# A change to a kernel

A Trainium2 kernel in Tile for eight cores. Each change is traced through the code before it is run; then its result is given, and at the end why.

## The inputs

From the reference program:

~~~python
kernel_name = 'mk_adj_ffn_d1_adj_r2_6ab273'
~~~

The reference program's inputs, by name, type and shape, before any split over the cores:

~~~text
x: bfloat16 [1354, 256]
adj: bfloat16 [1354, 1354]
L0_gnn_Wq: bfloat16 [256, 256]
L0_gnn_bq: bfloat16 [256]
L0_gnn_Wk: bfloat16 [256, 256]
L0_gnn_bk: bfloat16 [256]
L0_gnn_Wv: bfloat16 [256, 256]
L0_gnn_bv: bfloat16 [256]
L0_ffn_router_w: bfloat16 [256, 8]
L0_ffn_w1: bfloat16 [8, 256, 1024]
L0_ffn_b1: bfloat16 [8, 1024]
L0_ffn_w2: bfloat16 [8, 1024, 256]
L0_ffn_b2: bfloat16 [8, 256]
L0_ffn_gamma: bfloat16 [8, 256]
L0_ffn_beta: bfloat16 [8, 256]
~~~

## The kernel

This version passes the check below.

~~~python
import concourse.bass as bass
from concourse import mybir
from concourse.replica_groups import get_cc_xor_peer_info
AF = mybir.ActivationFunctionType
OP = mybir.AluOpType
AX = mybir.AxisListType
BF = mybir.dt.bfloat16
F32 = mybir.dt.float32
U32 = mybir.dt.uint32
ET = mybir.EngineType
N, D, F, E = 1354, 256, 1024, 8
NT = 11
TC = 170
HB = 85
C = 64
def input_shard_spec():
    return {}
def kernel(tc, ins, outs):
    nc = tc.nc
    with tc.sbuf_pool(name="sb", bufs=1) as sb, tc.psum_pool(name="ps", bufs=1) as ps:
        with tc.manual_schedule(engines={ET.PE, ET.DVE, ET.Activation, ET.Pool, ET.SP}):
            res, every = body(tc, nc, ins, sb, ps)
        gather(tc, nc, res, every, outs[0])
def gather(tc, nc, res, every, out):
    for h in range(2):
        nc.sync.dma_start(out=out[h * HB:(h + 1) * HB, :], in_=res[h][:])
    dup = 8 * TC - N
    with tc.collective(replica_groups=[list(range(8))], shared_outs=[t[:] for t in every], sems=2) as cc:
        for arm in tc.SwitchCoreId([ET.Pool], n=256):
            rank = arm.logical % 8
            if rank:
                to = get_cc_xor_peer_info(arm.logical, rank, node_id_4=arm.node_id_4)
                for h in range(2):
                    cc.remote_dma(every[h][:, rank - 1, :], res[h][:], remote_sem=cc.sems[h],
                                  pid=to.peer_pid, routing_id=to.peer_routing_id, dma_engine_mask=to.peer_dma_mask)
            else:
                inc = sum(get_cc_xor_peer_info(arm.logical + r, r, node_id_4=arm.node_id_4).peer_dma_mask.bit_count()
                          for r in range(1, 8))
                cc.wait_entry_barrier(synchronizes=[])
                for h in range(2):
                    cc.wait_inc(cc.sems[h], inc, acquire=[every[h][:]])
    rows = out[TC:7 * TC, :].rearrange("(r h p) d -> h p r d", h=2, p=HB)
    nc.sync.dma_start(out=rows[0], in_=every[0][:, :6, :])
    nc.scalar.dma_start(out=out[7 * TC:N - HB, :], in_=every[0][dup:, 6, :])
    nc.sync.dma_start(out=rows[1], in_=every[1][:, :6, :])
    nc.scalar.dma_start(out=out[N - HB:, :], in_=every[1][:, 6, :])
def body(tc, nc, ins, sb, ps):
    V, S, G, T = nc.vector, nc.scalar, nc.gpsimd, nc.tensor
    def st(shape, dt=F32, name=None, bufs=1):
        return sb.tile(shape, dt, name=name, tag=name, bufs=bufs)
    nbuf = {"A": 2, "B": 4, "C": 1, "D": 1}
    def pt(tag, dt=F32):
        w = 512 if dt == F32 else 1024
        return ps.tile([128, w], dt, name="ps_" + tag + ("f" if dt == F32 else "h"), tag=tag, bufs=nbuf[tag])
    x_sb = st([128, NT, D], BF, "x_sb")
    adj = st([HB, 2, N], BF, "adj")
    xo = st([HB, 2, D], BF, "xo")
    wq = st([128, 2, D], BF, "wq")
    wk = st([128, 2, D], BF, "wk")
    wv = st([128, 2, D], BF, "wv")
    ones = st([128, 512], BF, "ones")
    V.memset(ones[:], 1.0)
    V.memset(x_sb[64:128, NT - 1, :], 0.0)
    idf = st([128, 128], F32, "idf")
    G.memset(idf[:], 0.0)
    G.affine_select(out=idf[:], in_=idf[:], compare_op=OP.not_equal, fill=1.0, base=0,
                    pattern=[[-1, 128]], channel_multiplier=1)
    def ldx(a, b):
        nc.sync.dma_start(out=x_sb[:, a:b, :], in_=ins["x"][a * 128:b * 128, :].rearrange("(t p) d -> p t d", p=128))
    pid = nc.scalar.partition_id()
    start = nc.s_assert_within(pid * TC - (pid // 7) * (8 * TC - N), 0, N - TC,
                               skip_runtime_bounds_check_because="pid is in range(8)")
    S.dma_start(out=xo[:], in_=ins["x"][bass.ds(start, TC), :].rearrange("(h p) d -> p h d", p=HB))
    S.dma_start(out=adj[:], in_=ins["adj"][bass.ds(start, TC), :].rearrange("(h p) j -> p h j", p=HB))
    S.preload_act_table_set("natural_log_exp_and_others")
    ldx(0, 2)
    nc.sync.dma_start(out=wk[:], in_=ins["L0_gnn_Wk"].rearrange("(t p) d -> p t d", p=128))
    ldx(2, 5)
    nc.sync.dma_start(out=wq[:], in_=ins["L0_gnn_Wq"].rearrange("(t p) d -> p t d", p=128))
    ldx(5, 8)
    ldx(8, 10)
    nc.sync.dma_start(out=x_sb[:N - 1280, 10, :], in_=ins["x"][1280:N, :])
    rw = st([128, 2, E], BF, "rw")
    nc.sync.dma_start(out=rw[:], in_=ins["L0_ffn_router_w"].rearrange("(t p) e -> p t e", p=128))
    rows = st([64, 128], BF, "rows")
    nc.sync.dma_start(out=rows[:], in_=ins["L0_ffn_b1"].rearrange("e (t p) -> (e t) p", p=128))
    nc.sync.dma_start(out=wv[:], in_=ins["L0_gnn_Wv"].rearrange("(t p) d -> p t d", p=128))
    w1, w2 = [], []
    for e in range(E):
        w1.append(st([128, 2, F], BF, f"w1_{e}"))
        w2.append(st([128, 8, D], BF, f"w2_{e}"))
        nc.sync.dma_start(out=w1[e][:], in_=ins["L0_ffn_w1"][e].rearrange("(t p) f -> p t f", p=128))
        nc.sync.dma_start(out=w2[e][:], in_=ins["L0_ffn_w2"][e].rearrange("(t p) d -> p t d", p=128))
    epa = st([128, 1], F32, "epa")
    V.memset(epa[:], 1e-5)
    epb = st([128, 1], F32, "epb")
    V.memset(epb[:], 1e-6)
    onf = st([128, 128], F32, "onf")
    G.memset(onf[:], 1.0)
    idb = st([128, 128], BF, "idb")
    V.tensor_copy(out=idb[:], in_=idf[:])
    id2 = st([HB, HB], BF, "id2")
    V.tensor_scalar(out=id2[:], in0=idf[:HB, :HB], scalar1=2.0, scalar2=None, op0=OP.mult)
    bqc = st([128, 2], BF, "bqc")
    G.dma_start(out=bqc[:], in_=ins["L0_gnn_bq"].rearrange("(t p) -> p t", p=128))
    bvc = st([128, 2], BF, "bvc")
    G.dma_start(out=bvc[:], in_=ins["L0_gnn_bv"].rearrange("(t p) -> p t", p=128))
    bv = st([1, D], BF, "bv")
    G.dma_start(out=bv[:], in_=ins["L0_gnn_bv"].rearrange("(o d) -> o d", o=1))
    wb = [pt("D")]
    def W(n, cols=512):
        for _ in range(n):
            T.matmul(out=wb[0][:, :cols], lhsT=ones[:, :128], rhs=ones[:, :cols], start=True, stop=True,
                     skip_group_check=True)
    def rstd(o, var, eps):
        S.activation(out=o, in_=var, func=AF.Ln, bias=eps)
        S.activation(out=o, in_=o, func=AF.Exp, scale=-0.5)
    class LN:
        def __init__(self, src, n, parts, name):
            self.src, self.n, self.parts = src, n, parts
            self.bs = st([parts, n, 6], F32, name + "_bs")
            self.mv = st([parts, n, 2], F32, name + "_mv")
            self.rs = st([parts, n], F32, name + "_rs")
            self.nm = st([parts, n], F32, name + "_nm")
        def stat(self, *idx):
            for i in idx:
                V.bn_stats(out=self.bs[:, i, :], in_=self.src[:, i, :])
        def aggr(self):
            for i in range(self.n):
                V.bn_aggr(out=self.mv[:, i, :], in_=self.bs[:, i, :])
        def stats(self):
            self.stat(*range(self.n))
            self.aggr()
        def rstd(self):
            rstd(self.rs[:], self.mv[:, :, 1], epa[:self.parts, :])
        def nmr(self):
            G.tensor_tensor(out=self.nm[:], in0=self.mv[:, :, 0], in1=self.rs[:], op=OP.mult)
            G.tensor_scalar(out=self.nm[:], in0=self.nm[:], scalar1=-1.0, scalar2=None, op0=OP.mult)
        def norm(self, eng, out, i):
            if eng == "A":
                S.activation(out=out, in_=self.src[:, i, :], func=AF.Identity, bias=self.nm[:, i:i + 1],
                             scale=self.rs[:, i:i + 1])
            else:
                (V if eng == "V" else G).tensor_scalar(out=out, in0=self.src[:, i, :], scalar1=self.mv[:, i, 0:1],
                                                       scalar2=self.rs[:, i:i + 1], op0=OP.subtract, op1=OP.mult)
    xnT = st([128, 2, N], BF, "xnT")
    lgs = [LN(x_sb[:, 0:4, :], 4, 128, "ln0"), LN(x_sb[:, 4:8, :], 4, 128, "ln1"), LN(x_sb[:, 8:11, :], 3, 128, "ln2")]
    lg0, lg1, lg2 = lgs
    lgo = LN(xo, 2, HB, "lno")
    xno = st([HB, 2, D], BF, "xno")
    xnoT = st([128, 2, TC], BF, "xnoT")
    dg = [st([128, 128], BF, f"dg{t}") for t in range(NT)]
    def rsj(t):
        return lgs[t // 4].rs[:, t % 4:t % 4 + 1]
    def diag(t, eng):
        if eng == "A":
            S.activation(out=dg[t][:], in_=idb[:], func=AF.Copy, scale=rsj(t))
        else:
            (V if eng == "V" else G).tensor_scalar(out=dg[t][:], in0=idb[:], scalar1=rsj(t), scalar2=None, op0=OP.mult)
    def rows_of(t):
        return min(128, N - t * 128)
    def tr(a, n):
        p = pt("A")
        for i in range(n):
            m = rows_of(a + i)
            for dt in range(2):
                T.matmul(out=p[:, dt * 256 + i * 128:dt * 256 + i * 128 + m],
                         lhsT=x_sb[:m, a + i, dt * 128:(dt + 1) * 128], rhs=dg[a + i][:m, :m], start=True, stop=True)
        return p
    def ev(p, a, n, eng):
        m = min((a + n) * 128, N) - a * 128
        o = xnT[:, :, a * 128:a * 128 + m]
        i = p[:].rearrange("p (t j) -> p t j", t=2)[:, :, :m]
        V.tensor_copy(out=o, in_=i) if eng == "V" else S.copy(out=o, in_=i)
    def nmean(w, name):
        sm = st([128, 2], F32, name + "_s")
        jk = st([128, 2, D], BF, name + "_j")
        nm = st([128, 2], BF, name)
        for t in range(2):
            S.activation(out=jk[:, t, :], in_=w[:, t, :], func=AF.Copy, accum_out=sm[:, t:t + 1])
        S.mul(out=nm[:], in_=sm[:], mul=-1.0 / D)
        return nm
    W(8)
    nmk = nmean(wk, "nmk")
    lg0.stat(0, 1, 2)
    lgo.stats()
    lg0.stat(3)
    lg0.aggr()
    lgo.rstd()
    lg0.rstd()
    gm = st([128, 2, D], BF, "gm")
    pg = pt("C")
    for dt in range(2):
        for ot in range(2):
            l = wq[:, ot, dt * 128:(dt + 1) * 128]
            T.matmul(out=pg[:, dt * D:(dt + 1) * D], lhsT=l, rhs=wk[:, ot, :], start=(ot == 0), stop=False)
            T.matmul(out=pg[:, dt * D:(dt + 1) * D], lhsT=l, rhs=nmk[:, ot:ot + 1].to_broadcast([128, D]),
                     start=False, stop=(ot == 1))
    W(2)
    for h in range(2):
        lgo.norm("V", xno[:, h, :], h)
    S.mul(out=gm[:], in_=pg[:].rearrange("p (t d) -> p t d", t=2), mul=1.0 / 16)
    lg1.stat(0)
    p = pt("B", BF)
    for h in range(2):
        for dt in range(2):
            T.transpose(out=p[:, dt * 256 + h * 86:dt * 256 + h * 86 + HB],
                        in_=xno[:, h, dt * 128:(dt + 1) * 128], identity=idb[:HB, :HB])
    diag(0, "V")
    diag(1, "V")
    diag(2, "A")
    diag(3, "A")
    p0 = tr(0, 2)
    for h in range(2):
        V.tensor_copy(out=xnoT[:, :, h * HB:(h + 1) * HB],
                      in_=p[:, :512].rearrange("p (t i) -> p t i", t=2)[:, :, h * 86:h * 86 + HB])
    ev(p0, 0, 2, "A")
    pc = pt("B")
    for dt in range(2):
        for ot in range(2):
            o = pc[:, 16 + dt:17 + dt]
            T.matmul(out=o, lhsT=wk[:, ot, dt * 128:(dt + 1) * 128], rhs=bqc[:, ot:ot + 1], start=(ot == 0), stop=False)
            T.matmul(out=o, lhsT=nmk[:, ot:ot + 1].to_broadcast([128, 128]), rhs=bqc[:, ot:ot + 1], start=False,
                     stop=(ot == 1))
    W(2)
    p1 = tr(2, 2)
    ev(p1, 2, 2, "A")
    tT = st([128, 2, TC], BF, "tT")
    ptt = [pt("C"), pt("B")]
    for dt2 in range(2):
        for dt in range(2):
            T.matmul(out=ptt[dt2][:, :TC], lhsT=gm[:, dt, dt2 * 128:(dt2 + 1) * 128],
                     rhs=xnoT[:, dt, :], start=(dt == 0), stop=(dt == 1))
    for dt in range(2):
        T.matmul(out=pc[:, 0:E], lhsT=ones[:, :128], rhs=rw[:, dt, :], start=(dt == 0), stop=(dt == 1))
    T.matmul(out=pc[:, 64:128], lhsT=rows[:], rhs=idb[:64, :64], start=True, stop=True)
    kb = st([128, 2], F32, "kb")
    V.tensor_scalar(out=kb[:], in0=pc[:, 16:18], scalar1=1.0 / 16, scalar2=None, op0=OP.mult)
    lg1.stat(1)
    for dt in range(2):
        V.tensor_scalar(out=tT[:, dt, :], in0=ptt[dt][:, :TC], scalar1=kb[:, dt:dt + 1], scalar2=None, op0=OP.add)
    lg1.stat(2, 3)
    lg1.aggr()
    lg1.rstd()
    diag(4, "A")
    diag(5, "A")
    diag(6, "G")
    diag(7, "G")
    lg2.stats()
    rwc = st([128, 2, E], F32, "rwc")
    rwp = st([128, 2, 2, E], BF, "rwp")
    for dt in range(2):
        V.scalar_tensor_tensor(out=rwc[:, dt, :], in0=pc[:, 0:E], scalar=-1.0 / D, in1=rw[:, dt, :],
                               op0=OP.mult, op1=OP.add)
    bcol = st([128, 64], F32, "bcol")
    groups = [(0, 512), (512, 1024), (1024, N)]
    sc = {}
    mxs = st([HB, 2, 3], F32, "mxs")
    nmx = st([HB, 2], F32, "nmx")
    def sadj(h, b, tag="B"):
        j0, j1 = groups[b]
        p = sc[h, b] = pt(tag)
        T.matmul(out=p[:HB, :j1 - j0], lhsT=id2[:], rhs=adj[:, h, j0:j1], start=True, stop=False)
    def scores(h, b):
        j0, j1 = groups[b]
        for dt in range(2):
            T.matmul(out=sc[h, b][:HB, :j1 - j0], lhsT=tT[:, dt, h * HB:(h + 1) * HB], rhs=xnT[:, dt, j0:j1],
                     start=False, stop=(dt == 1))
    def smax(h, b):
        j0, j1 = groups[b]
        V.tensor_reduce(out=mxs[:, h, b:b + 1], in_=sc[h, b][:HB, :j1 - j0], axis=AX.X, op=OP.max)
    def neg(h):
        V.tensor_reduce(out=nmx[:, h:h + 1], in_=mxs[:, h, :], axis=AX.X, op=OP.max, negate=True)
    sadj(0, 0)
    scores(0, 0)
    sadj(1, 0)
    scores(1, 0)
    p2 = tr(4, 2)
    p3 = tr(6, 2)
    sadj(0, 1)
    smax(0, 0)
    smax(1, 0)
    ev(p2, 4, 2, "A")
    ev(p3, 6, 2, "A")
    S.copy(out=bcol[:], in_=pc[:, 64:128])
    lg2.rstd()
    diag(8, "A")
    diag(9, "G")
    diag(10, "G")
    p4 = tr(8, 2)
    scores(0, 1)
    sadj(1, 1)
    scores(1, 1)
    ev(p4, 8, 2, "A")
    p5 = tr(10, 1)
    ev(p5, 10, 1, "A")
    smax(0, 1)
    smax(1, 1)
    sadj(0, 2, "D")
    sadj(1, 2, "C")
    scores(0, 2)
    scores(1, 2)
    smax(0, 2)
    neg(0)
    smax(1, 2)
    neg(1)
    nmv = nmean(wv, "nmv")
    G.tensor_copy(out=rwp[:, :, 0, :], in_=rwc[:])
    G.tensor_tensor(out=rwp[:, :, 1, :], in0=rwc[:], in1=rwp[:, :, 0, :], op=OP.subtract)
    b1r = st([128, E, 128], BF, "b1r")
    G.memset(b1r[:], 0.0)
    G.dma_start(out=b1r[0:4, :, :], in_=ins["L0_ffn_b1"][:, :F // 2].rearrange("e (t p) -> t e p", p=128))
    gam = st([E, D], BF, "gam")
    G.dma_start(out=gam[:], in_=ins["L0_ffn_gamma"][:, :])
    rows2 = st([16, 128], BF, "rows2")
    G.dma_start(out=rows2[:], in_=ins["L0_ffn_b2"].rearrange("e (t p) -> (e t) p", p=128))
    bet = st([E, D], BF, "bet")
    G.dma_start(out=bet[:], in_=ins["L0_ffn_beta"][:, :])
    eq = st([128, 4, 128], BF, "eq")
    G.affine_select(out=eq[:], in_=ones[:, :].rearrange("p (q r) -> p q r", q=4), compare_op=OP.is_ge, fill=0.0,
                    base=0, pattern=[[128, 4], [1, 128]], channel_multiplier=-C)
    G.affine_select(out=eq[:], in_=eq[:], compare_op=OP.is_ge, fill=0.0, base=C - 1,
                    pattern=[[-128, 4], [-1, 128]], channel_multiplier=C)
    tri = st([HB, HB], BF, "tri")
    G.affine_select(out=tri[:], in_=ones[:HB, :HB], compare_op=OP.is_ge, fill=0.0, base=0,
                    pattern=[[1, HB]], channel_multiplier=-1)
    ioe = st([HB, E], F32, "ioe")
    G.iota(ioe[:], pattern=[[1, E]], base=0, channel_multiplier=0, allow_small_or_imprecise_dtypes=True)
    iot = st([HB, C, E], BF, "iot")
    G.iota(iot[:], pattern=[[1, C], [0, E]], base=1, channel_multiplier=0, allow_small_or_imprecise_dtypes=True)
    every = [st([HB, 7, D], BF, f"every{h}") for h in range(2)]
    for t in every:
        G.memset(t[:], 0.0)
    pw = pt("A", BF)
    for dt in range(2):
        for h in range(2):
            T.transpose(out=pw[:, dt * 256 + h * 86:dt * 256 + h * 86 + HB],
                        in_=xo[:, h, dt * 128:(dt + 1) * 128], identity=idb[:HB, :HB])
    pvt = pt("A")
    for dt in range(2):
        for ot in range(2):
            o = pvt[:, dt * D + ot * 128:dt * D + (ot + 1) * 128]
            T.matmul(out=o, lhsT=wv[:, ot, dt * 128:(dt + 1) * 128], rhs=idb[:], start=True, stop=False)
            T.matmul(out=o, lhsT=nmv[:, ot:ot + 1].to_broadcast([128, 128]), rhs=idb[:], start=False, stop=True)
    xoT = st([128, 2, 172], BF, "xoT")
    S.copy(out=xoT[:], in_=pw[:, :512].rearrange("p (t i) -> p t i", t=2)[:, :, :172])
    wvT = st([128, 2, D], BF, "wvT")
    S.copy(out=wvT[:], in_=pvt[:].rearrange("p (t d) -> p t d", t=2))
    pv = pt("A")
    for dt in range(2):
        for ot in range(2):
            for k in range(2):
                o = pv[:, dt * E:(dt + 1) * E]
                T.matmul(out=o, lhsT=wv[:, ot, dt * 128:(dt + 1) * 128], rhs=rwp[:, ot, k, :],
                         start=(ot == 0 and k == 0), stop=False, skip_group_check=True)
                T.matmul(out=o, lhsT=nmv[:, ot:ot + 1].to_broadcast([128, 128]), rhs=rwp[:, ot, k, :],
                         start=False, stop=(ot == 1 and k == 1), skip_group_check=True)
    for h in range(2):
        for dt in range(2):
            for k in range(2):
                o = pv[:HB, 256 + h * E:256 + (h + 1) * E]
                T.matmul(out=o, lhsT=bvc[:, dt:dt + 1].to_broadcast([128, HB]), rhs=rwp[:, dt, k, :],
                         start=(dt == 0 and k == 0), stop=False, skip_group_check=True)
                T.matmul(out=o, lhsT=xoT[:, dt, h * 86:h * 86 + HB], rhs=rwp[:, dt, k, :],
                         start=False, stop=(dt == 1 and k == 1), skip_group_check=True)
    pvs = st([128, 2, 2 * E], F32, "pvs")
    S.copy(out=pvs[:, 0, :], in_=pv[:, 0:2 * E])
    S.copy(out=pvs[:HB, 1, :], in_=pv[:HB, 256:256 + 2 * E])
    wvr = st([128, 2, 2, E], BF, "wvr")
    wvp = pvs[:, 0, :].rearrange("p (t e) -> p t e", t=2)
    G.tensor_copy(out=wvr[:, :, 0, :], in_=wvp)
    G.tensor_tensor(out=wvr[:, :, 1, :], in0=wvp, in1=wvr[:, :, 0, :], op=OP.subtract)
    P = st([HB, 2, N], BF, "P")
    PT = st([128, NT, TC], BF, "PT")
    rsum = st([HB, 2, 3], F32, "rsum")
    for h, b in ((0, 0), (0, 1), (1, 0), (1, 1), (0, 2), (1, 2)):
        j0, j1 = groups[b]
        S.activation(out=P[:, h, j0:j1], in_=sc[h, b][:HB, :j1 - j0], func=AF.Exp, bias=nmx[:, h:h + 1],
                     accum_out=rsum[:, h, b:b + 1])
    pu = []
    prev = None
    def uacc(ts):
        for t in ts:
            m = rows_of(t)
            for dt in range(2):
                T.matmul(out=pu[dt][:, :TC], lhsT=x_sb[:m, t, dt * 128:(dt + 1) * 128], rhs=PT[:m, t, :],
                         start=(t == 0), stop=(t == NT - 1))
    for ts in ((0, 1), (2, 3), (4, 5), (6, 7), (8, 9), (10,)):
        p = pt("A", BF)
        for h in range(2):
            for i, t in enumerate(ts):
                m = rows_of(t)
                T.transpose(out=p[:m, i * 256 + h * 86:i * 256 + h * 86 + HB], in_=P[:, h, t * 128:t * 128 + m],
                            identity=idb[:HB, :HB])
        for i, t in enumerate(ts):
            m = rows_of(t)
            V.tensor_scalar(out=PT[:m, t, :].rearrange("p (h i) -> p h i", h=2),
                            in0=p[:m, i * 256:i * 256 + 172].rearrange("p (h i) -> p h i", h=2)[:, :, :HB],
                            scalar1=rsj(t)[:m], scalar2=None, op0=OP.mult)
        if prev is None:
            pu += [pt("B"), pt("B")]
        else:
            uacc(prev)
        prev = ts
    acc = pt("D")
    for h in range(2):
        T.matmul(out=acc[:HB, h * D:(h + 1) * D], lhsT=ones[0:1, :HB], rhs=bv[:], start=(h == 0), stop=False,
                 skip_group_check=True)
        T.matmul(out=acc[:HB, h * D:(h + 1) * D], lhsT=idb[:HB, :HB], rhs=xo[:, h, :], start=False, stop=False,
                 skip_group_check=True)
    uacc(prev)
    wb[0] = pt("A")
    rsi = st([HB, 2], F32, "rsi")
    V.tensor_reduce(out=rsi[:], in_=rsum[:], axis=AX.X, op=OP.add)
    V.reciprocal(out=rsi[:], in_=rsi[:])
    uT = st([128, 2, TC], BF, "uT")
    V.tensor_copy(out=uT[:, 0, :], in_=pu[0][:, :TC])
    S.copy(out=uT[:, 1, :], in_=pu[1][:, :TC])
    pla, px = pt("B"), pt("B")
    for h in range(2):
        for dt in range(2):
            for k in range(2):
                T.matmul(out=pla[:HB, h * E:(h + 1) * E], lhsT=uT[:, dt, h * HB:(h + 1) * HB],
                         rhs=wvr[:, dt, k, :], start=(dt == 0 and k == 0), stop=(dt == 1 and k == 1),
                         skip_group_check=True)
    for h in range(2):
        for dt in range(2):
            T.matmul(out=px[:HB, h * D:(h + 1) * D], lhsT=uT[:, dt, h * HB:(h + 1) * HB], rhs=wvT[:, dt, :],
                     start=(dt == 0), stop=(dt == 1))
    at = st([HB, 2, D], BF, "at")
    pl = st([HB, 2 * E], F32, "pl")
    for h in range(2):
        V.scalar_tensor_tensor(out=pl[:, h * E:(h + 1) * E], in0=pla[:HB, h * E:(h + 1) * E], scalar=rsi[:, h:h + 1],
                               in1=pvs[:HB, 1, h * E:(h + 1) * E], op0=OP.mult, op1=OP.add)
        S.activation(out=at[:, h, :], in_=px[:HB, h * D:(h + 1) * D], func=AF.Copy, scale=rsi[:, h:h + 1])
        T.matmul(out=acc[:HB, h * D:(h + 1) * D], lhsT=idb[:HB, :HB], rhs=at[:, h, :],
                 start=False, stop=(h == 1), skip_group_check=True)
    x1 = acc[:HB, :].rearrange("p (h d) -> p h d", h=2)
    lx = LN(x1, 2, HB, "lx")
    v8 = st([HB, 2, 8], F32, "v8")
    i8 = st([HB, 2, 8], U32, "i8")
    for h in range(2):
        V.max(out=v8[:, h, :], in_=pl[:HB, h * E:(h + 1) * E])
    for h in range(2):
        V.max_index(out=i8[:, h, :], in_max=v8[:, h, :], in_values=pl[:HB, h * E:(h + 1) * E])
    mk = st([HB, 2, 2, E], BF, "mk")
    V.tensor_tensor(out=mk[:], in0=ioe[:].unsqueeze(1).unsqueeze(1).to_broadcast([HB, 2, 2, E]),
                    in1=i8[:, :, 0:2].rearrange("p h k -> p k h").unsqueeze(3).to_broadcast([HB, 2, 2, E]),
                    op=OP.is_equal)
    ms = st([HB, 2, E], BF, "ms")
    V.tensor_tensor(out=ms[:], in0=mk[:, 0], in1=mk[:, 1], op=OP.add)
    lx.stats()
    lx.rstd()
    W(1)
    pp = pt("A")
    T.matmul(out=pp[:HB, 0:E], lhsT=tri[:], rhs=ms[:, 0, :], start=True, stop=True)
    T.matmul(out=pp[:HB, E:2 * E], lhsT=tri[:], rhs=ms[:, 1, :], start=True, stop=False)
    T.matmul(out=pp[:HB, E:2 * E], lhsT=ones[:HB, :HB], rhs=ms[:, 0, :], start=False, stop=True)
    W(3)
    pm = st([HB, 2, E], BF, "pm")
    V.tensor_tensor(out=pm[:], in0=pp[:HB, :2 * E].rearrange("p (h e) -> p h e", h=2), in1=ms[:], op=OP.mult)
    sel = st([HB, 2, C, E], BF, "sel")
    def mksel(h):
        V.tensor_tensor(out=sel[:, h], in0=iot[:], in1=pm[:, h, :].unsqueeze(1).to_broadcast([HB, C, E]),
                        op=OP.is_equal)
    mksel(0)
    V.scalar_tensor_tensor(out=lx.nm[:], in0=lx.mv[:, :, 0], scalar=-1.0, in1=lx.rs[:], op0=OP.mult, op1=OP.mult)
    xf = st([HB, 2, D], BF, "xf")
    lx.norm("A", xf[:, 0, :], 0)
    mksel(1)
    lx.norm("A", xf[:, 1, :], 1)
    gamb = st([128, 4, D], BF, "gamb")
    for q2 in range(2):
        p = pt("B")
        for k in range(2):
            T.matmul(out=p[:, k * D:(k + 1) * D], lhsT=eq[:E, 2 * q2 + k, :], rhs=gam[:], start=True, stop=True)
        S.copy(out=gamb[:, 2 * q2:2 * q2 + 2, :], in_=p[:].rearrange("p (t d) -> p t d", t=2))
    W(4)
    p2c = pt("C")
    T.matmul(out=p2c[:, :16], lhsT=rows2[:], rhs=idb[:16, :16], start=True, stop=True)
    b2c = st([128, 16], F32, "b2c")
    S.copy(out=b2c[:], in_=p2c[:, :16])
    xs = st([128, 2, E, C], BF, "xs")
    for dt in range(2):
        p = pt("B")
        for h in range(2):
            T.matmul(out=p[:], lhsT=xf[:, h, dt * 128:(dt + 1) * 128], rhs=sel[:, h].rearrange("p c e -> p (c e)"),
                     start=(h == 0), stop=(h == 1))
        i = p[:].rearrange("p (c e) -> p e c", e=E)
        for e0 in (0, 4):
            if dt == 0:
                V.tensor_copy(out=xs[:, dt, e0:e0 + 4], in_=i[:, e0:e0 + 4])
            else:
                S.copy(out=xs[:, dt, e0:e0 + 4], in_=i[:, e0:e0 + 4])
    xsb = st([128, 2, E, C], BF, "xsb")
    for dt in range(2):
        G.tensor_tensor(out=xsb[:, dt], in0=xs[:, dt],
                        in1=b2c[:].rearrange("p (e t) -> p t e", t=2)[:, dt, :].unsqueeze(2).to_broadcast([128, E, C]),
                        op=OP.add)
    dl = st([HB, 2], F32, "dl")
    V.tensor_tensor(out=dl[:], in0=v8[:, :, 1], in1=v8[:, :, 0], op=OP.subtract)
    V.tensor_tensor(out=dl[:], in0=dl[:], in1=lx.rs[:], op=OP.mult)
    g2 = st([HB, 2, 2], F32, "g2")
    ex = st([HB, 2], F32, "ex")
    S.activation(out=ex[:], in_=dl[:], func=AF.Exp)
    V.tensor_scalar(out=dl[:], in0=ex[:], scalar1=1.0, scalar2=None, op0=OP.add)
    V.reciprocal(out=g2[:, 0, :], in_=dl[:])
    V.tensor_tensor(out=g2[:, 1, :], in0=ex[:], in1=g2[:, 0, :], op=OP.mult)
    wm = st([HB, 2, 2, E], F32, "wm")
    G.tensor_tensor(out=wm[:], in0=mk[:], in1=g2[:].unsqueeze(3).to_broadcast([HB, 2, 2, E]), op=OP.mult)
    wt = st([HB, 2, E], BF, "wt")
    G.tensor_tensor(out=wt[:], in0=wm[:, 0], in1=wm[:, 1], op=OP.add)
    ws = st([HB, 2, E, C], BF, "ws")
    for h in range(2):
        G.tensor_tensor(out=ws[:, h], in0=sel[:, h].rearrange("p c e -> p e c"),
                        in1=wt[:, h, :].unsqueeze(2).to_broadcast([HB, E, C]), op=OP.mult)
    hTs, pzs, zts = {}, {}, {}
    def Hst(e):
        hT = hTs[e] = st([128, 8, C], BF, "hT", bufs=3)
        pa, pb = pt("B"), pt("B")
        for ft in range(4, 8):
            for dt in range(2):
                T.matmul(out=pa[:, (ft - 4) * C:(ft - 3) * C], lhsT=w1[e][:, dt, ft * 128:(ft + 1) * 128],
                         rhs=xs[:, dt, e, :], start=(ft == 4 and dt == 0), stop=(ft == 7 and dt == 1))
        T.matmul(out=pb[:, :4 * C], lhsT=b1r[:, e, :], rhs=eq[:, 0:2, :].rearrange("p q r -> p (q r)"),
                 start=True, stop=False)
        for ft in range(4):
            for dt in range(2):
                T.matmul(out=pb[:, ft * C:(ft + 1) * C], lhsT=w1[e][:, dt, ft * 128:(ft + 1) * 128],
                         rhs=xs[:, dt, e, :], start=False, stop=(ft == 3 and dt == 1))
        for ft in range(4, 8):
            S.activation(out=hT[:, ft, :], in_=pa[:, (ft - 4) * C:(ft - 3) * C], func=AF.Relu,
                         bias=bcol[:, e * 8 + ft:e * 8 + ft + 1])
        V.tensor_scalar(out=hT[:, 0:4, :], in0=pb[:, :4 * C].rearrange("p (t c) -> p t c", c=C),
                        scalar1=0.0, scalar2=None, op0=OP.max)
    def Zst(e):
        q, e2 = divmod(e, 2)
        if e2 == 0:
            pzs[q] = pt("A")
        pz, hT = pzs[q], hTs[e]
        for ft in range(8):
            for dt in range(2):
                o = dt * 128 + e2 * C
                T.matmul(out=pz[:, o:o + C], lhsT=w2[e][:, ft, dt * 128:(dt + 1) * 128], rhs=hT[:, ft, :],
                         start=(e2 == 0 and ft == 0 and dt == 0), stop=(e2 == 1 and dt == 1 and ft == 7))
        if e2 == 1:
            zT = zts[q] = st([128, 2, 2, C], BF, "zT", bufs=2)
            V.tensor_tensor(out=zT[:], in0=pz[:, :256].rearrange("p (t e c) -> p t e c", t=2, e=2),
                            in1=xsb[:, :, e - 1:e + 1, :], op=OP.add)
    zgs = {}
    def Tst(q):
        z = pt("C" if q % 2 == 0 else "B")
        zT = zts[q]
        for dt in range(2):
            T.matmul(out=z[:, dt * 128:(dt + 1) * 128], lhsT=zT[:, dt].rearrange("p e c -> p (e c)"), rhs=idb[:],
                     start=True, stop=True)
        for h in range(2):
            T.matmul(out=z[:, 256 + h * HB:256 + (h + 1) * HB],
                     lhsT=ws[:, h, 2 * q:2 * q + 2, :].rearrange("p e c -> p (e c)"), rhs=idb[:HB, :HB],
                     start=True, stop=True)
        bs = st([128, 6], F32, "zbs", bufs=2)
        mv = st([128, 2], F32, "zmv", bufs=2)
        V.bn_stats(out=bs[:], in_=z[:, :D])
        V.bn_aggr(out=mv[:], in_=bs[:])
        zgs[q] = z, mv
    def Rst(q):
        z, mv = zgs[q]
        rs = st([128, 1], F32, "zrs", bufs=2)
        rstd(rs[:], mv[:, 1:2], epb[:])
        zg = st([128, D], BF, "zg", bufs=2)
        V.scalar_tensor_tensor(out=zg[:], in0=z[:, :D], scalar=mv[:, 0:1], in1=gamb[:, q, :],
                               op0=OP.subtract, op1=OP.mult)
        wsT = st([128, TC], BF, "wsT", bufs=2)
        S.activation(out=wsT[:], in_=z[:, 256:256 + TC], func=AF.Copy, scale=rs[:])
        zgs[q] = zg, wsT
    def ACC(q):
        zg, wsT = zgs[q]
        for h in range(2):
            T.matmul(out=acc[:HB, h * D:(h + 1) * D], lhsT=wsT[:, h * HB:(h + 1) * HB], rhs=zg[:],
                     start=False, stop=(q == 3), skip_group_check=True)
    W(1)
    Hst(0)
    Hst(1)
    Zst(0)
    p = pt("C")
    for h in range(2):
        T.matmul(out=p[:E, h * HB:(h + 1) * HB], lhsT=wt[:, h, :], rhs=idb[:HB, :HB], start=True, stop=True)
    wtT = st([E, TC], BF, "wtT")
    S.copy(out=wtT[:], in_=p[:E, :TC])
    Hst(2)
    Zst(1)
    for h in range(2):
        T.matmul(out=acc[:HB, h * D:(h + 1) * D], lhsT=wtT[:, h * HB:(h + 1) * HB], rhs=bet[:],
                 start=False, stop=False, skip_group_check=True)
    Hst(3)
    Zst(2)
    Tst(0)
    Hst(4)
    Rst(0)
    Zst(3)
    Hst(5)
    Zst(4)
    ACC(0)
    Tst(1)
    Hst(6)
    Rst(1)
    Zst(5)
    Hst(7)
    Zst(6)
    ACC(1)
    Tst(2)
    Zst(7)
    Rst(2)
    Tst(3)
    Rst(3)
    ACC(2)
    ACC(3)
    res = [st([HB, D], BF, f"res{h}") for h in range(2)]
    V.tensor_copy(out=res[0][:], in_=acc[:HB, :D])
    S.copy(out=res[1][:], in_=acc[:HB, D:])
    return res, every
~~~

## The check

Each version is built for the chip and then run in the instruction-level simulator with its race detector on. The run must end, and the outputs must be finite and agree with the reference within bounds. A version can fail by a data race, a semaphore race, a deadlock, NaN or inf, wrong values, a read of memory that it has not written, or a refusal by the build. The simulator fills memory that was never written with NaN and refuses most reads of bytes that still belong to an earlier tile. Tile gives a tile its slot at its first write; tiles of one tag take their slots in the order in which the code first writes them, while other ready work may be reordered; a deadlock over slots is found when the kernel is built.

## Change 1, to the kernel above

~~~diff
--- before.py
+++ after.py
@@ -215,44 +215,37 @@
         V.tensor_copy(out=xnoT[:, :, h * HB:(h + 1) * HB],
                       in_=p[:, :512].rearrange("p (t i) -> p t i", t=2)[:, :, h * 86:h * 86 + HB])
     ev(p0, 0, 2, "A")
-    pc = pt("B")
+    pk = pt("B")
     for dt in range(2):
         for ot in range(2):
-            o = pc[:, 16 + dt:17 + dt]
+            o = pk[:, dt:dt + 1]
             T.matmul(out=o, lhsT=wk[:, ot, dt * 128:(dt + 1) * 128], rhs=bqc[:, ot:ot + 1], start=(ot == 0), stop=False)
             T.matmul(out=o, lhsT=nmk[:, ot:ot + 1].to_broadcast([128, 128]), rhs=bqc[:, ot:ot + 1], start=False,
                      stop=(ot == 1))
-    W(2)
-    p1 = tr(2, 2)
-    ev(p1, 2, 2, "A")
+    kb = st([128, 2], F32, "kb")
+    V.tensor_scalar(out=kb[:], in0=pk[:, 0:2], scalar1=1.0 / 16, scalar2=None, op0=OP.mult)
     tT = st([128, 2, TC], BF, "tT")
     ptt = [pt("C"), pt("B")]
     for dt2 in range(2):
         for dt in range(2):
             T.matmul(out=ptt[dt2][:, :TC], lhsT=gm[:, dt, dt2 * 128:(dt2 + 1) * 128],
                      rhs=xnoT[:, dt, :], start=(dt == 0), stop=(dt == 1))
-    for dt in range(2):
-        T.matmul(out=pc[:, 0:E], lhsT=ones[:, :128], rhs=rw[:, dt, :], start=(dt == 0), stop=(dt == 1))
-    T.matmul(out=pc[:, 64:128], lhsT=rows[:], rhs=idb[:64, :64], start=True, stop=True)
-    kb = st([128, 2], F32, "kb")
-    V.tensor_scalar(out=kb[:], in0=pc[:, 16:18], scalar1=1.0 / 16, scalar2=None, op0=OP.mult)
+    p1 = tr(2, 2)
     lg1.stat(1)
-    for dt in range(2):
-        V.tensor_scalar(out=tT[:, dt, :], in0=ptt[dt][:, :TC], scalar1=kb[:, dt:dt + 1], scalar2=None, op0=OP.add)
+    S.activation(out=tT[:, 1, :], in_=ptt[1][:, :TC], func=AF.Identity, bias=kb[:, 1:2])
+    V.tensor_scalar(out=tT[:, 0, :], in0=ptt[0][:, :TC], scalar1=kb[:, 0:1], scalar2=None, op0=OP.add)
+    ev(p1, 2, 2, "A")
     lg1.stat(2, 3)
     lg1.aggr()
     lg1.rstd()
+    lg2.stats()
     diag(4, "A")
     diag(5, "A")
-    diag(6, "G")
-    diag(7, "G")
-    lg2.stats()
-    rwc = st([128, 2, E], F32, "rwc")
-    rwp = st([128, 2, 2, E], BF, "rwp")
-    for dt in range(2):
-        V.scalar_tensor_tensor(out=rwc[:, dt, :], in0=pc[:, 0:E], scalar=-1.0 / D, in1=rw[:, dt, :],
-                               op0=OP.mult, op1=OP.add)
-    bcol = st([128, 64], F32, "bcol")
+    diag(6, "V")
+    diag(7, "V")
+    lg2.rstd()
+    diag(8, "G")
+    diag(9, "G")
     groups = [(0, 512), (512, 1024), (1024, N)]
     sc = {}
     mxs = st([HB, 2, 3], F32, "mxs")
@@ -278,21 +271,17 @@
     p2 = tr(4, 2)
     p3 = tr(6, 2)
     sadj(0, 1)
-    smax(0, 0)
-    smax(1, 0)
     ev(p2, 4, 2, "A")
     ev(p3, 6, 2, "A")
-    S.copy(out=bcol[:], in_=pc[:, 64:128])
-    lg2.rstd()
-    diag(8, "A")
-    diag(9, "G")
-    diag(10, "G")
+    smax(0, 0)
+    diag(10, "V")
+    smax(1, 0)
+    scores(0, 1)
     p4 = tr(8, 2)
-    scores(0, 1)
+    p5 = tr(10, 1)
     sadj(1, 1)
     scores(1, 1)
     ev(p4, 8, 2, "A")
-    p5 = tr(10, 1)
     ev(p5, 10, 1, "A")
     smax(0, 1)
     smax(1, 1)
@@ -300,11 +289,22 @@
     sadj(1, 2, "C")
     scores(0, 2)
     scores(1, 2)
+    pc = pt("A")
+    for dt in range(2):
+        T.matmul(out=pc[:, 0:E], lhsT=ones[:, :128], rhs=rw[:, dt, :], start=(dt == 0), stop=(dt == 1))
+    T.matmul(out=pc[:, 64:128], lhsT=rows[:], rhs=idb[:64, :64], start=True, stop=True)
+    pcs = st([128, 128], F32, "pcs")
+    S.copy(out=pcs[:], in_=pc[:, :128])
+    bcol = pcs[:, 64:128]
+    rwc = st([128, 2, E], F32, "rwc")
+    rwp = st([128, 2, 2, E], BF, "rwp")
     smax(0, 2)
     neg(0)
     smax(1, 2)
     neg(1)
     nmv = nmean(wv, "nmv")
+    G.tensor_scalar(out=pcs[:, 0:E], in0=pcs[:, 0:E], scalar1=-1.0 / D, scalar2=None, op0=OP.mult)
+    G.tensor_tensor(out=rwc[:], in0=rw[:], in1=pcs[:, 0:E].unsqueeze(1).to_broadcast([128, 2, E]), op=OP.add)
     G.tensor_copy(out=rwp[:, :, 0, :], in_=rwc[:])
     G.tensor_tensor(out=rwp[:, :, 1, :], in0=rwc[:], in1=rwp[:, :, 0, :], op=OP.subtract)
     b1r = st([128, E, 128], BF, "b1r")
@@ -343,9 +343,9 @@
             T.matmul(out=o, lhsT=wv[:, ot, dt * 128:(dt + 1) * 128], rhs=idb[:], start=True, stop=False)
             T.matmul(out=o, lhsT=nmv[:, ot:ot + 1].to_broadcast([128, 128]), rhs=idb[:], start=False, stop=True)
     xoT = st([128, 2, 172], BF, "xoT")
-    S.copy(out=xoT[:], in_=pw[:, :512].rearrange("p (t i) -> p t i", t=2)[:, :, :172])
+    V.tensor_copy(out=xoT[:], in_=pw[:, :512].rearrange("p (t i) -> p t i", t=2)[:, :, :172])
     wvT = st([128, 2, D], BF, "wvT")
-    S.copy(out=wvT[:], in_=pvt[:].rearrange("p (t d) -> p t d", t=2))
+    V.tensor_copy(out=wvT[:], in_=pvt[:].rearrange("p (t d) -> p t d", t=2))
     pv = pt("A")
     for dt in range(2):
         for ot in range(2):
@@ -364,8 +364,8 @@
                 T.matmul(out=o, lhsT=xoT[:, dt, h * 86:h * 86 + HB], rhs=rwp[:, dt, k, :],
                          start=False, stop=(dt == 1 and k == 1), skip_group_check=True)
     pvs = st([128, 2, 2 * E], F32, "pvs")
-    S.copy(out=pvs[:, 0, :], in_=pv[:, 0:2 * E])
-    S.copy(out=pvs[:HB, 1, :], in_=pv[:HB, 256:256 + 2 * E])
+    V.tensor_copy(out=pvs[:, 0, :], in_=pv[:, 0:2 * E])
+    V.tensor_copy(out=pvs[:HB, 1, :], in_=pv[:HB, 256:256 + 2 * E])
     wvr = st([128, 2, 2, E], BF, "wvr")
     wvp = pvs[:, 0, :].rearrange("p (t e) -> p t e", t=2)
     G.tensor_copy(out=wvr[:, :, 0, :], in_=wvp)
~~~

### Trace

1. The hunks, in order.
 - Hunk 1 (early): the key-bias columns move from `pc` to `pk` (tag B, one bank, columns 0:2). `kb` is read straight after. `tr(2, 2)` goes after the `ptt` matmuls and one `W(2)` goes. `tT[:, 1]` is made on ScalarE. `lg2.stats()` and `lg2.rstd()` come earlier. diag 6, 7 go to VectorE, 8 to GpSimd. The old `rwc` and `bcol` go.
 - Hunk 2: `smax`, `diag(10, "V")`, `scores(0, 1)`, `p4` and `p5` are reordered.
 - Hunk 3: `pc = pt("A")`, its router and b1 matmuls, a new `pcs` [128, 128] F32, `bcol = pcs[:, 64:128]`, and `rwc` computed on GpSimd.
 - Hunks 4 and 5: the copies of `xoT`, `wvT` and `pvs` go from ScalarE to VectorE.

2. Slots of tag B (4). First writes in order: `p` (xnoT transposes), `pk`, `ptt[1]`, `sc[0,0]`, `sc[1,0]`, `sc[0,1]`, `sc[1,1]`. `sc[1,0]` needs the slot of `p`, released by the VectorE copies into `xnoT`. `sc[0,1]` needs `pk`, whose last reader is `V.tensor_scalar(out=kb[:], in0=pk[:, 0:2]`. `sc[1,1]` needs `ptt[1]`, whose reader is the ScalarE write of `tT[:, 1, :]`. All these readers come before the writes that need them and wait only on earlier matmuls. No cycle appears here.

3. Tags C and D (1 each). C: `pg`, then `ptt[0]`, which waits for `S.mul(out=gm[:]`, then `sc[1,2]`, which waits for the VectorE `tT[:, 0]`. D: `wb[0]`, then `sc[0,2]`; the last `W` on the D tile is the `W(2)` before `lgo.norm`. The later `W(1)` runs after `wb[0] = pt("A")`. Both hold.

4. Tag A (2). Order: `p0`, `p1`, `p2`, `p3`, `p4`, `p5`, `pc`, `pw`, `pvt`, `pv`.
 - `p2` waits on `ev(p0)` and `p3` on `ev(p1)`, both earlier on ScalarE.
 - `p4` waits on `ev(p2)`, and `p5` on `ev(p3)`.
 - `pc` waits on `ev(p4)`, and `pw` on `ev(p5)`.
 - `pvt` waits on `S.copy(out=pcs[:]`, and `pv` on the VectorE `xoT` copy.
 Could ScalarE or VectorE sit in front of a reader that PE needs? VectorE runs `smax(0, 0)`, `diag(10, "V")`, `smax(1, 0)`; these need only `scores(0, 0)` and `scores(1, 0)`, and `lg2.rs` from ScalarE. PE issues those scores before `p2`. `p5` needs `dg[10]`, which is then ready. The chain runs forward, so no slot deadlock.

5. Order of the new diagonals. `lg2.rstd()` follows `lg2.stats()`, and `diag(8, "G")`, `diag(9, "G")` follow it, so `rsj(8)`, `rsj(9)` read written `lg2.rs`. `lg2.stats()` reads `x_sb[:, 8:11, :]`; tile 10 has rows 0:74 from the DMA and 64:128 zeroed at the start, so all 128 partitions are written. Values do not change.

6. The bias move. `pk[:, 0:1]` and `pk[:, 1:2]` each take `start=(ot == 0)`, then accumulate, the second group after the first has stopped. The Trainium skill's page on PSUM says a `first_mm` clears bits but keeps data, so column 0 survives the start of column 1. `kb` scales by 1/16 as before. `AF.Identity` with a [128, 1] bias reads PSUM, which ScalarE may do, and writes bf16 SBUF. `scores` reads both halves of `tT` after their writers.

7. The `pc` tile now. The writes into it are `out=pc[:, 0:E]` with E = 8 (columns 0..7, two trips) and `out=pc[:, 64:128]` (one matmul, 64 columns). Each matmul fills 128 partitions: `lhsT=ones[:, :128]` has 128 columns, and `lhsT=rows[:]` is [64, 128], so M = 128. No other line writes `pc`. Columns 8..63, that is 56 fp32 = 224 bytes per partition, get no write under this name.

8. The read: `S.copy(out=pcs[:], in_=pc[:, :128])`. It takes columns 0..127, so columns 8..63 are in it. Whose bytes are they? By step 4 `pc` is the seventh tile of a two-slot tag, so its bank last held `p4`. `tr(8, 2)` wrote `p[:, dt * 256 + i * 128 : ...]` with m = 128, i.e. columns 0..511. So bytes 32..255 of the bank still belong to `p4`.

9. Does any matmul claim those columns? `start=True` at `pc[:, 0:8]` and at `pc[:, 64:128]` clears `has_written` over the bank but not data, and neither access pattern names columns 8..63. A cleared bit is not a write. The read is therefore of bytes that still belong to an earlier tile, which the check refuses.

10. Compare the old code: `in0=pc[:, 0:E]`, `in0=pc[:, 16:18]` and `in_=pc[:, 64:128]` read exactly the written columns. The unused 8..63 of `pcs` are harmless as values, since only `pcs[:, 0:E]` and `bcol` are consumed later, but the copy itself already reads them.

11. A similar-looking read: `xoT` takes `[:, :, :172]` of `pw`, with 85-column transposes at 0 and 86. Pads 85 and 171 are the half-words after an odd count, and the Trainium skill says of a 2-byte PE transpose that such a half-word is written as zero. So that read differs from step 8: its pad is written. Moving it to VectorE keeps the same bytes.

12. The remaining new operands.
 - `G.tensor_scalar` and `G.tensor_tensor` touch `pcs`, `rw` and `rwc`, all SBUF, so GpSimd's lack of PSUM access does not matter.
 - The in-place scale of `pcs[:, 0:E]` is disjoint from `bcol`.
 - `rwc` is rw − sum/D, as before.
 - The `pvs` copies read `pv[:, 0:16]` and `pv[:HB, 256:272]`, both fully written; the VectorE output is SBUF.
 - `pcs` adds 512 bytes per partition and takes `bcol`'s 256 away, so space growth is negligible.

13. Weighing. Slots, values and engine legality hold. The one fault is certain on any schedule: `S.copy(out=pcs[:], in_=pc[:, :128])` covers 56 columns that only `p4` had written. Nothing earlier in the run fails, and the build finds no slot cycle. The forecast is a refused read of another tile's data at that copy.

Verdict before the run: it reads memory that it has not written, or goes out of bounds (chance of passing: 4 in 100).

### Result

The version read memory that it had not written, or went out of bounds.

~~~text
concourse.bass_interp.WorkerFailure: Worker process crashed during simulation: 1 (exit code 1), 2 (exit code 1), 3 (exit code 1), 4 (exit code 1), 5 (exit code 1), 6 (exit code 1), 7 (exit code 1), 8 (exit code 1)
Worker 1 raised RuntimeError: Attempt to read data for psum tensor ps_Af_377 (id: 19) accessed memory that's potentially conflicting with
- ps_Af_353 (line 54, id: 14)
(The other workers' errors are in this exception's `raised`, and on stderr.)
~~~

## Trying a fix

Step 8 found it: `ps_Af_377` is `pc`, and `ps_Af_353` is its slot's earlier tile, `p4`. The new single `S.copy` also takes columns 8..63, which no matmul into `pc` writes. The repair must copy only columns 0:E and 64:128, all that is used later.

~~~diff
--- before.py
+++ after.py
@@ -295,5 +295,6 @@
     T.matmul(out=pc[:, 64:128], lhsT=rows[:], rhs=idb[:64, :64], start=True, stop=True)
     pcs = st([128, 128], F32, "pcs")
-    S.copy(out=pcs[:], in_=pc[:, :128])
+    S.copy(out=pcs[:, 0:E], in_=pc[:, 0:E])
+    S.copy(out=pcs[:, 64:128], in_=pc[:, 64:128])
     bcol = pcs[:, 64:128]
     rwc = st([128, 2, E], F32, "rwc")
~~~

Both copies read exactly what the matmuls into `pc` wrote, and GpSimd and `bcol` use only those parts of `pcs`. The gap in `pcs` stays unwritten and unread. The patch adds one ScalarE instruction, which waits only on earlier matmuls, and no tile or slot. The slot order of steps 2 to 4 is unchanged. The remaining risk is a later fault that the refused read hid; none shows in the code. Chance of passing: 93 in 100.

The patched version passed the check.

The run confirms that with the gap left out of the reads nothing later in the change fails the check; the patched version was not run on a chip. The patch cures the fault by removing the read, and gives up only the single merged copy. "The repair must copy only columns 0:E and 64:128" is too strong: placing both groups side by side would also leave no gap. No other printed copy shows the slip.

## Why change 1 failed

The deciding rule is the check's: most reads of bytes that still belong to an earlier tile are refused, a ScalarE copy's included, even where no later line uses the values. Before the change each reader of `pc` took exactly a written group, so the gap was never read. A chip would only copy stale `p4` values into `pcs[:, 8:64]`, so the result there would not depend on them.

The trace in hindsight. The forecast was right. Steps 7 to 9 decided it, and recounted they hold; step 10 rightly finds the gap unused later. Step 2 closes too strongly with "All these readers come before the writes that need them and wait only on earlier matmuls": the reader of `ptt[1]` also waits for `kb` from VectorE. No cycle follows, since `kb` needs only `pk`. Step 13 says that only `p4` had written the 56 columns; `p0` and `p2` had written them too, in the same slot, and `p4` was the last. The patched version, with the same slot order, settles the doubts over slots and over `xoT`.

To carry over. When several separate PSUM evacuations are merged into one wider copy, check that the writes into that tile cover every partition and column of the copied range, gaps between the groups included.
